# A change to a kernel

A Trainium2 kernel in Tile. Each change is traced through the code before it is run; then its result is given, and at the end why.

## The inputs

From the reference program:

~~~python
kernel_name = 'mk_adaln_ffn_d1_seqx_r4_50c2d7'
_drawn_inputs = setup_inputs
def setup_inputs(seed: int=0):
    np.random.seed(seed)
    _w = jnp.asarray
    def _rec_inputs():
        import jax
        import jax.numpy as jnp
        _rk = jax.random.key(seed)
        x = -1.394e-06 + 0.9999 * jax.random.normal(jax.random.fold_in(_rk, 1), (16, 256, 512), jnp.float32)
        _lenS = 256 - jax.random.randint(jax.random.fold_in(_rk, 7), (16,), 0, max(1, 256 // 4) + 1, jnp.int32)
        _lenS2 = 256 - jax.random.randint(jax.random.fold_in(_rk, 8), (16,), 0, max(1, 256 // 4) + 1, jnp.int32)
        cond_2048 = -0.00499425 + 1.0058 * jax.random.normal(jax.random.fold_in(_rk, 11), (16, 512), jnp.float32)
        return (x, cond_2048)
    x, cond_2048 = _rec_inputs()
    def _L0_cond_setup():
        import jax, jax.numpy as jnp
        import numpy as np
        B, T, D = (16, 128, 512)
        key = jax.random.key(seed)
        k0, k1, k2, k3 = jax.random.split(key, 4)
        scale = 1.0 / np.sqrt(D)
        return {'initial_state': jax.random.normal(k0, (B, D), jnp.float32), 'inputs': jax.random.normal(k1, (B, T, D), jnp.float32), 'W_ih': jax.random.normal(k2, (D, 3 * D), jnp.float32) * scale, 'W_hh': jax.random.normal(k3, (D, 3 * D), jnp.float32) * scale, 'b_ih': jnp.zeros((3 * D,), jnp.float32), 'b_hh': jnp.zeros((3 * D,), jnp.float32)}
    _L0_cond_all = _L0_cond_setup()
    _L0_cond_in = {k: v for k, v in _L0_cond_all.items() if k in ('W_ih', 'W_hh', 'b_ih', 'b_hh')}
    del _L0_cond_all
    def _L0_ffn_setup():
        import jax, jax.numpy as jnp
        import numpy as np
        NUM_EXPERTS = 16
        C = 1.0
        key = jax.random.key(seed)
        k1, k2, k3 = jax.random.split(key, 3)
        b, s, h = (4, 512, 512)
        return {'x': jax.random.normal(k1, (b, s, h), dtype=jnp.float32), 'router_w': jax.random.normal(k2, (h, NUM_EXPERTS), dtype=jnp.float32) * 0.02, 'router_b': jnp.zeros((NUM_EXPERTS,), dtype=jnp.float32), 'expert_w': jax.random.normal(k3, (h, h), dtype=jnp.float32) * 0.02, 'expert_b': jnp.zeros((h,), dtype=jnp.float32)}
    _L0_ffn_all = _L0_ffn_setup()
    _L0_ffn_in = {k: v for k, v in _L0_ffn_all.items() if k in ('router_w', 'router_b', 'expert_w', 'expert_b')}
    del _L0_ffn_all
    return {'x': x, 'cond_2048': cond_2048, 'L0_cond_W_ih': _L0_cond_in['W_ih'], 'L0_cond_W_hh': _L0_cond_in['W_hh'], 'L0_cond_b_ih': _L0_cond_in['b_ih'], 'L0_cond_b_hh': _L0_cond_in['b_hh'], 'L0_ffn_router_w': _L0_ffn_in['router_w'], 'L0_ffn_router_b': _L0_ffn_in['router_b'], 'L0_ffn_expert_w': _L0_ffn_in['expert_w'], 'L0_ffn_expert_b': _L0_ffn_in['expert_b']}
def setup_inputs(seed=0):
    import zlib
    import numpy as np
    out = dict(_drawn_inputs(seed))
    spreads = {'L0_cond_b_ih': (0.0, 0.8),
     'L0_cond_b_hh': (0.0, 0.8),
     'L0_ffn_router_b': (0.0, 0.8),
     'L0_ffn_expert_b': (0.0, 0.718)}
    factors = {'cond_2048': 8.0, 'L0_cond_W_hh': 4.561, 'L0_ffn_router_w': 3.627}
    for name, (base, spread) in spreads.items():
        noise = np.random.default_rng([zlib.crc32(name.encode()), seed]).standard_normal(out[name].shape)
        drawn = base * np.exp(spread * noise) if base else spread * noise
        out[name] = jnp.asarray(drawn.astype(out[name].dtype))
    for name, factor in factors.items():
        out[name] = (out[name] * factor).astype(out[name].dtype)
    return out
~~~

## The kernel

This version passes the check below.

~~~python
from contextlib import ExitStack
import concourse.bass as bass
import concourse.tile as tile
from concourse import mybir
from concourse.masks import make_identity
from concourse._compat import with_exitstack
F32 = mybir.dt.float32
BF16 = mybir.dt.bfloat16
F16 = mybir.dt.float16
I32 = mybir.dt.int32
AF = mybir.ActivationFunctionType
ALU = mybir.AluOpType
AX = mybir.AxisListType
@with_exitstack
def kernel_body(
    ctx: ExitStack,
    tc: tile.TileContext,
    x: bass.AP,
    cond: bass.AP,
    w_ih: bass.AP,
    w_hh: bass.AP,
    b_ih: bass.AP,
    b_hh: bass.AP,
    router_w: bass.AP,
    router_b: bass.AP,
    expert_w: bass.AP,
    expert_b: bass.AP,
    out: bass.AP,
):
    nc = tc.nc
    B, T, D = x.shape
    E = router_w.shape[1]
    P = 128
    QD = 32
    KC = D // P
    TG = P // B
    NG = T // TG
    TOPK = min(B * T // E, B * T)
    const = ctx.enter_context(tc.tile_pool(name="const", bufs=1))
    xs = const.tile([P, NG, D], F32, name="xs")
    ht = const.tile([P, NG, KC, P], F32, name="ht")
    HD = D // 2
    ewr = const.tile([P, KC, E + D], F32, name="ewr")
    rb = const.tile([P, E], F32, name="rb")
    lg = const.tile([P, E, NG], F32, name="lg")
    eb = const.tile([P, D], F32, name="eb")
    tot = const.tile([P, NG], F32, name="tot")
    QG = NG * E // P
    GH = P // E
    ident = const.tile([P, P], F32, name="ident")
    same_f = const.tile([P, P], F32, name="same_f")
    same_h = const.tile([P, P], F16, name="same_h")
    before_f = const.tile([P, P], F32, name="before_f")
    row_of = const.tile([P, GH], F32, name="row_of")
    ones_b = const.tile([P, B], F32, name="ones_b")
    zero = const.tile([P, QD], BF16, name="zero")
    nc.gpsimd.memset(zero, 0.0)
    def make_masks():
        make_identity(nc, ident)
        nc.gpsimd.memset(ones_b, 1.0)
        shift = GH.bit_length() - 1
        at = xs[:, NG - 7, 0:3].bitcast(I32)
        nc.gpsimd.iota(at[:, 0:1], pattern=[[0, 1]], base=0, channel_multiplier=1)
        nc.vector.tensor_single_scalar(at[:, 1:2], at[:, 0:1], shift, ALU.logical_shift_right)
        nc.vector.tensor_single_scalar(at[:, 2:3], at[:, 0:1], GH - 1, ALU.bitwise_and)
        at_f = xs[:, NG - 8, 0:3]
        nc.vector.tensor_copy(at_f, at)
        to_i = xs[:, NG - 9, 0 : 2 * P].bitcast(I32).rearrange("p (o e h) -> p o e h", o=2, h=GH)
        nc.gpsimd.iota(to_i[:, 0, :, :], pattern=[[1, E], [0, GH]], base=0, channel_multiplier=0)
        nc.gpsimd.iota(to_i[:, 1, :, :], pattern=[[0, E], [1, GH]], base=0, channel_multiplier=0)
        to = xs[:, NG - 10, 0 : 2 * P].rearrange("p (o n) -> p o n", o=2)
        nc.vector.tensor_copy(to, to_i.rearrange("p o e h -> p o (e h)"))
        nc.vector.tensor_scalar(same_f, to[:, 0, :], at_f[:, 1:2], None, ALU.is_equal)
        nc.vector.tensor_copy(same_h, same_f)
        nc.vector.tensor_scalar(before_f, to[:, 1, :], at_f[:, 2:3], None, ALU.is_gt)
        nc.vector.tensor_tensor(before_f, before_f, same_f, ALU.mult)
        nc.vector.tensor_scalar(row_of, to[:, 1, 0:GH], at_f[:, 2:3], None, ALU.is_equal)
    def begin_sums(bank):
        n = bank.shape[-1]
        for j in range(KC):
            nc.tensor.matmul(
                bank[QD * j : QD * (j + 1)],
                zero,
                zero[:, 0:E].unsqueeze(1).to_broadcast([P, n // E, E]),
                start=True,
                stop=True,
                tile_position=(0, QD * j),
            )
    late_groups = [g for g in range(NG) if g % 2 or g == NG - 2]
    def wide(g):
        return ht[:, g, :, :].rearrange("p k d -> p (k d)")
    ps_m = ctx.enter_context(tc.tile_pool(name="ps_m", bufs=2, space=bass.MemoryType.PSUM))
    def late_part(g, pe, part):
        k, h = divmod(part, 2)
        cols = slice(HD * h, HD * (h + 1))
        for j in range(KC):
            q = slice(QD * j, QD * (j + 1))
            nc.tensor.matmul(
                pe[q, cols],
                ht[:, g, k, q],
                ewr[:, k, E:][:, cols],
                start=False,
                stop=(k == KC - 1),
                tile_position=(0, QD * j),
                skip_group_check=True,
            )
    late = []
    late_sums = {}
    late_done = []
    gated = []
    def late_begin(pool, fresh=True):
        g = late_groups[len(late_done) + len(late)]
        pe = pool.tile([P, D], F32, name="pe", tag="pe")
        if fresh:
            begin_sums(pe)
        nc.scalar.copy(pe, eb)
        late.append((g, pe))
    def late_parts():
        for i, g in enumerate(late_groups):
            _, pe = late[0]
            for part in range(2 * KC):
                late_part(g, pe, part)
                if part == KC and i + 2 < len(late_groups):
                    n = (i + 2) % 5
                    late_begin(ps_m if n < 2 else late_pool[0], fresh=i < 3)
                if part == 2 * KC - 1:
                    late.pop(0)
                    late_done.append(g)
                    if gated:
                        late_sums[g] = pe
                    else:
                        nc.scalar.copy(wide(g), pe)
                yield
    late_pool = []
    parts = late_parts()
    def expert_for(n):
        for _ in range(n):
            next(parts, None)
    with (
        tc.tile_pool(name="wts", bufs=1) as wts,
        tc.tile_pool(name="xa", bufs=1) as xap,
        tc.tile_pool(name="xT", bufs=2) as xtp,
        tc.tile_pool(name="gates", bufs=1) as gp,
        tc.tile_pool(name="states", bufs=1) as sp,
        tc.tile_pool(name="ps_g", bufs=1, space=bass.MemoryType.PSUM) as ps_g,
    ):
        hs = sp.tile([P, KC, 2 * TG + 1, B], F32, name="hs")
        def slot(s):
            return 1 + (s - 1) % (2 * TG) if s else 0
        wih = wts.tile([P, KC, 3, D], F32, name="wih")
        whh = wts.tile([P, KC, 3, D], F32, name="whh")
        bias = wts.tile([P, 3, P], F32, name="bias")
        nb = wts.tile([P, P + E], F32, name="nb")
        b_raw = xs[0:2, NG - 4 : NG - 1, :]
        b_n = xs[0:1, NG - 1, :]
        b_r = xs[0:1, NG - 6, 0:E]
        c0 = xs[:, NG - 5, 0:P]
        ones = wts.tile([2, QD], F32, name="ones")
        nc.vector.memset(ones, 1.0)
        ra = [ps_g.tile([P, 2, P], F32, name=f"ra{i}") for i in range(2)]
        hn = [ps_g.tile([P, P + E], F32, name=f"hn{i}") for i in range(2)]
        zz = [ps_g.tile([P, P], F32, name=f"zz{i}") for i in range(2)]
        def quadrant(j, m=QD):
            return slice(QD * j, QD * j + m)
        def columns(ap, j):
            return ap.rearrange("p (c j i) -> p j c i", j=KC, i=QD)[:, j]
        def load_rows(dst, src, form):
            rows = src.rearrange(form, c=KC)
            for h in range(2):
                ks = slice(KC // 2 * h, KC // 2 * (h + 1))
                queues[h].dma_start(out=dst[:, ks, :], in_=rows[:, ks, :])
        xT = {}
        def load_xa(g, xa, j, qs):
            for o in range(2):
                q = QD * j + B * o
                qs[o].dma_start(
                    out=xa[q : q + B],
                    in_=x[:, g * TG + o : (g + 1) * TG : 2, j * P : (j + 1) * P],
                )
        def load_x(g, j, s):
            cols = slice(j * P, (j + 1) * P)
            nc.gpsimd.tensor_copy(xs[0:1, g, cols][:, 0:1], hs[0:1, 0, slot(s), 0:1])
            nc.sync.dma_start(out=xs[:, g, cols], in_=x[:, g * TG : (g + 1) * TG, cols])
        def new_xa():
            return xap.tile([P, TG // 2, P], F32, name="xa")
        def turn_x(g, xa, pairs=slice(0, TG // 2)):
            if g not in xT:
                xT[g] = xtp.tile([P, TG // 2, P], F32, name="xt")
            nc.vector.transpose(
                xT[g][:, pairs, :].rearrange("p q (c r) -> p q c r", c=KC),
                xa[:, pairs, :].rearrange("p q (i c) -> p q c i", c=KC),
            )
        queues = (nc.sync, nc.scalar)
        ET = mybir.EngineType
        xa0 = new_xa()
        xa1 = new_xa()
        with tc.manual_schedule(engines={ET.SP, ET.Activation, ET.Pool}):
            def load_pair(p, qs):
                for j in range(KC):
                    qs[j % 2].dma_start(
                        out=xa0[quadrant(j), p, :],
                        in_=x[:, 2 * p : 2 * p + 2, j * P : (j + 1) * P].rearrange("b o d -> o b d"),
                    )
            for i, gate in enumerate((0, 2, 1)):
                load_rows(wih[:, :, i, :], w_ih[:, gate * D : (gate + 1) * D], "(p c) n -> p c n")
            for gate in (0, 2, 1):
                load_rows(whh[:, :, gate, :], w_hh[:, gate * D : (gate + 1) * D], "(c p) n -> p c n")
            load_pair(0, (nc.gpsimd, nc.gpsimd))
            for dst, src in (
                (b_raw[0:1], b_ih.rearrange("(o g d) -> o g d", o=1, d=D)),
                (b_raw[1:2], b_hh.rearrange("(o g d) -> o g d", o=1, d=D)),
                (b_n, b_hh[2 * D :].rearrange("(o d) -> o d", o=1)),
                (b_r, router_b.rearrange("(o e) -> o e", o=1)),
            ):
                nc.gpsimd.dma_start(out=dst, in_=src)
            nc.gpsimd.memset(c0, 0.0)
            for j in range(KC):
                nc.gpsimd.dma_start(
                    out=c0[QD * j : QD * j + B, :].rearrange("b (c i) -> b c i", c=KC), in_=columns(cond, j)
                )
            load_pair(1, (nc.gpsimd, nc.gpsimd))
            for p in range(2, TG // 2):
                load_pair(p, (nc.sync, nc.sync))
            for j in range(KC):
                load_xa(1, xa1, j, (nc.sync, nc.sync))
            nc.sync.dma_start(out=ewr[:, :, E:], in_=expert_w.rearrange("(c p) n -> p c n", c=KC))
            nc.sync.dma_start(out=ewr[:, :, 0:E], in_=router_w.rearrange("(c p) n -> p c n", c=KC))
            nc.sync.dma_start(out=eb, in_=expert_b.rearrange("(o d) -> o d", o=1).to_broadcast([P, D]))
            nc.sync.dma_start(out=rb, in_=router_b.rearrange("(o e) -> o e", o=1).to_broadcast([P, E]))
        def biases(i):
            for dst, rows in (
                (ra[i][:, 0, :], b_raw[:, 0, :]),
                (ra[i][:, 1, :], b_raw[0:1, 2, :]),
                (hn[i][:, 0:P], b_n),
                (hn[i][:, P:], b_r),
                (zz[i], b_raw[:, 1, :]),
            ):
                for j in range(KC):
                    nc.tensor.matmul(
                        dst[quadrant(j)],
                        ones[0 : rows.shape[0]],
                        columns(rows, j) if rows.shape[-1] == D else rows,
                        start=False,
                        stop=True,
                        tile_position=(0, QD * j),
                        skip_group_check=True,
                    )
        turned = gp.tile([P, P], F32, name="nT")
        def of_step(ap, odd):
            return ap.rearrange("p (c q b) -> p c q b", q=2, b=B)[:, :, odd, :]
        def gather(g):
            n = TG - 1 if g == NG - 1 else TG
            at = slot(g * TG + 1)
            for k in range(KC):
                nc.gpsimd.tensor_copy(
                    ht[:, g, k, :].rearrange("p (b t) -> p b t", t=TG)[:, :, 0:n],
                    hs[:, k, at : at + n, :].rearrange("p t b -> p b t"),
                )
        def less_max(g, l):
            mx = gp.tile([P, 1], F32, name="mx")
            nc.vector.tensor_reduce(mx, l, AX.X, ALU.max)
            nc.vector.tensor_scalar(lg[:, :, g], l, mx, None, ALU.subtract)
        def logits(g, pl):
            for k in range(KC):
                for j in range(KC):
                    nc.tensor.matmul(
                        pl[quadrant(j)],
                        ht[:, g, k, quadrant(j)],
                        ewr[:, k, 0:E],
                        start=False,
                        stop=(k == KC - 1),
                        tile_position=(0, QD * j),
                        skip_group_check=True,
                    )
        pes = {}
        def expert(g, unit):
            quarter, k = divmod(unit, KC)
            if unit == 0:
                pes[g] = [ps_m.tile([P, D], F32, name="pe", tag="pe")[:, 0:n] for n in (E + HD, HD)]
            pe = pes[g][quarter // 2]
            w = pe.shape[-1] // 2
            at = w * (quarter % 2)
            src = at + (E + HD) * (quarter // 2)
            for j in range(KC):
                nc.tensor.matmul(
                    pe[quadrant(j), at : at + w],
                    ht[:, g, k, quadrant(j)],
                    ewr[:, k, src : src + w],
                    start=(k == 0),
                    stop=(k == KC - 1),
                    tile_position=(0, QD * j),
                )
        def expert_done(g):
            l = gp.tile([P, E], F32, name="l")
            nc.vector.tensor_tensor(l, pes[g][0][:, 0:E], rb, ALU.add)
            less_max(g, l)
            for h, pe in enumerate(pes[g]):
                d = slice(HD * h, HD * (h + 1))
                nc.vector.tensor_tensor(wide(g)[:, d], pe if h else pe[:, E:], eb[:, d], ALU.add)
        def preset(p):
            nc.scalar.copy(ra[p % 2], bias[:, 0:2, :])
            nc.scalar.copy(hn[p % 2], nb)
            nc.scalar.copy(zz[p % 2], bias[:, 2, :])
        def x_part(p, k, z):
            g, pair = divmod(p, TG // 2)
            lhs = xT[g][:, pair, QD * k : QD * (k + 1)]
            for j in range(KC):
                q = quadrant(j)
                dst, rhs = (
                    (zz[p % 2][q], columns(wih[:, k, 2, :], j))
                    if z
                    else (ra[p % 2][q], columns(wih[:, k, 0:2, :].rearrange("p g d -> p (g d)"), j))
                )
                nc.tensor.matmul(
                    dst, lhs, rhs, start=False, stop=(k == KC - 1), tile_position=(0, QD * j), skip_group_check=True
                )
        def h_part(s, gate, ks):
            p, odd = divmod(s, 2)
            m = QD if odd else B
            dst, gate_ = {"r": (ra[p % 2][:, 0, :], 0), "z": (zz[p % 2], 1), "n": (hn[p % 2][:, 0:P], 2)}[gate]
            for k in ks:
                lhs = hs[:, k, slot(s) - odd : slot(s) + 1, :].rearrange("p t b -> p (t b)")
                for j in range(KC):
                    nc.tensor.matmul(
                        dst[quadrant(j, m)],
                        lhs,
                        columns(whh[:, k, gate_, :], j),
                        start=False,
                        stop=(k == KC - 1),
                        tile_position=(0, QD * j),
                        skip_group_check=True,
                    )
        idle = ps_m.tile([P, D], F32, name="idle", tag="pe")
        def keep_clock(n):
            for _ in range(n):
                begin_sums(idle)
        with tc.manual_schedule(engines={ET.PE, ET.DVE}):
            for i in range(2):
                for bank in (ra[i].rearrange("p g d -> p (g d)"), hn[i], zz[i]):
                    begin_sums(bank)
            keep_clock(16)
            turn_x(0, xa0, slice(0, 1))
            for z in (False, True):
                for k in range(KC):
                    x_part(0, k, z)
            keep_clock(2)
            biases(1)
            biases(0)
            keep_clock(2)
            nc.vector.tensor_copy(bias[:, 0:2, :], ra[1])
            nc.vector.tensor_copy(nb, hn[1])
            nc.vector.tensor_copy(bias[:, 2, :], zz[1])
            turn_x(0, xa0, slice(1, 2))
            for z in (False, True):
                for k in range(KC):
                    x_part(1, k, z)
            nc.vector.transpose(turned, c0)
            nc.vector.tensor_copy(hs[:, :, 0, :], of_step(turned, 0))
        make_masks()
        xa_next = xa1
        first, second = range(KC // 2), range(KC // 2, KC)
        def deferred(g):
            return g in late_groups
        with tc.manual_schedule(engines={ET.PE, ET.Activation, ET.DVE, ET.Pool, ET.SP}):
            units = []
            for s in range(T):
                p, odd = divmod(s, 2)
                g, c = divmod(s, TG)
                for ks in (first, second):
                    h_part(s, "r", ks)
                    h_part(s, "n", ks)
                h_part(s, "z", range(KC))
                if g and c == 0:
                    gather(g - 1)
                    if not deferred(g - 1):
                        units = [(g - 1, unit) for unit in range(16)]
                apart = g and c < 2 and deferred(g - 1)
                if 2 <= s < T - 2:
                    n_ra = 2 if apart else 3
                    for k in range(n_ra, KC) if odd else range(n_ra):
                        x_part(p + 1, k, False)
                    if odd:
                        for k in range(KC):
                            x_part(p + 1, k, True)
                if apart and c == 0:
                    logits(g - 1, hn[(p + 1) % 2][:, P:])
                elif not apart:
                    for _ in range(2 if c == TG - 2 else 1):
                        if units:
                            expert(*units.pop(0))
                r = gp.tile([P, P], F32, name="r")
                nc.scalar.activation(r, ra[p % 2][:, 0, :], AF.Sigmoid)
                halves = [
                    (half, slice(QD * ks[0], QD * (ks[-1] + 1)), slice(ks[0], ks[-1] + 1))
                    for half, ks in enumerate((first, second))
                ]
                t, n, nT, zT = (
                    [gp.tile([P, P // 2], F32, name=f"{name}{half}") for half in range(2)]
                    for name in ("t", "n", "nT", "zT")
                )
                u, v = (
                    [gp.tile([P, KC // 2, B], F32, name=f"{name}{half}") for half in range(2)]
                    for name in ("u", "v")
                )
                zs = gp.tile([P, P], F32, name="zs")
                for half, cols, ks in halves:
                    nc.vector.tensor_tensor(t[half], r[:, cols], hn[p % 2][:, cols], ALU.mult)
                for half, cols, ks in halves:
                    nc.vector.tensor_tensor(t[half], t[half], ra[p % 2][:, 1, cols], ALU.add)
                for half, cols, ks in halves:
                    nc.scalar.activation(n[half], t[half], AF.Tanh)
                nc.scalar.activation(zs, zz[p % 2], AF.Sigmoid)
                def turn_n(half):
                    nc.vector.transpose(nT[half], n[half])
                def turn_z(half):
                    nc.vector.transpose(zT[half], zs[:, halves[half][1]])
                def less_n(half):
                    nc.vector.tensor_tensor(
                        u[half], hs[:, halves[half][2], slot(s), :], of_step(nT[half], odd), ALU.subtract
                    )
                def by_z(half):
                    nc.vector.tensor_tensor(v[half], u[half], of_step(zT[half], odd), ALU.mult)
                def plus_n(half):
                    nc.vector.tensor_tensor(
                        hs[:, halves[half][2], slot(s + 1), :], v[half], of_step(nT[half], odd), ALU.add
                    )
                for f, half in (
                    (turn_n, 0), (turn_n, 1), (less_n, 0), (turn_z, 0), (less_n, 1),
                    (by_z, 0), (plus_n, 0), (turn_z, 1), (by_z, 1), (plus_n, 1),
                ):
                    f(half)
                if odd and p + 2 < T // 2:
                    preset(p + 2)
                if s == 1:
                    turn_x(0, xa0, slice(2, TG // 2))
                if apart and c == 0:
                    less_max(g - 1, hn[(p + 1) % 2][:, P:])
                if g > 1 and c == TG - 1 and not deferred(g - 2):
                    expert_done(g - 2)
                if c == 3 and g + 1 < NG:
                    turn_x(g + 1, xa_next)
                if c < KC:
                    load_x(g, c, s)
                elif g + 2 < NG:
                    if c == KC:
                        xa_next = new_xa()
                    j = c - KC
                    nc.gpsimd.tensor_copy(xa_next[quadrant(j), 0, 0:1], hs[quadrant(j), 0, slot(s), 0:1])
                    load_xa(g + 2, xa_next, j, (nc.sync, nc.sync))
                if s == T - 2:
                    gather(NG - 1)
                if s in (T - 6, T - 4):
                    late_begin(ps_m)
            old, new = slice(0, NG - 1), slice(NG - 1, NG)
            def softmax(gs):
                nc.vector.reciprocal(tot[:, gs], tot[:, gs])
                n = gs.stop - gs.start
                nc.vector.tensor_tensor(
                    lg[:, :, gs], lg[:, :, gs], tot[:, gs].unsqueeze(1).to_broadcast([P, E, n]), ALU.mult
                )
            def exp_sum(gs):
                nc.scalar.activation(lg[:, :, gs], lg[:, :, gs], AF.Exp)
                nc.vector.tensor_reduce(tot[:, gs], lg[:, :, gs].rearrange("p e g -> p g e"), AX.X, ALU.add)
            nc.vector.tensor_copy(
                ht[:, NG - 1, :, :].rearrange("p k (b t) -> p k b t", t=TG)[:, :, :, TG - 1], hs[:, :, slot(T), :]
            )
            logits(NG - 1, hn[(T // 2) % 2][:, P:])
            expert_for(4)
            exp_sum(old)
            less_max(NG - 1, hn[(T // 2) % 2][:, P:])
            softmax(old)
            exp_sum(new)
            softmax(new)
    with (
        tc.tile_pool(name="route", bufs=1) as rt,
        tc.tile_pool(name="work", bufs=2) as wk,
        tc.tile_pool(name="ps_s", bufs=1, space=bass.MemoryType.PSUM) as ps_s,
        tc.tile_pool(name="ps_c", bufs=1, space=bass.MemoryType.PSUM) as ps_c,
        tc.tile_pool(name="ps_n", bufs=1, space=bass.MemoryType.PSUM) as ps_n,
        tc.tile_pool(name="ps_e", bufs=3, space=bass.MemoryType.PSUM) as ps_e,
    ):
        late_pool.append(ps_e)
        sT = rt.tile([P, QG * P], F32, name="sT")
        ge = rt.tile([P, QG * P], BF16, name="ge")
        at_least = rt.tile([P, QG * P], F32, name="at_least")
        by_row = lambda ap: ap.rearrange("p (q b t) -> p b q t", q=QG, b=B)
        by_step = lambda ap: ap.rearrange("p b (q t) -> p b q t", q=QG)
        def count(at, name):
            cnt = wk.tile([P, 1], F16, name=name)
            with nc.allow_low_precision("whole numbers up to a row's length, exact in float16"):
                nc.vector.tensor_scalar(
                    ge, sT, at.bitcast(F32), None, ALU.is_ge, ALU.add, accum_out=cnt
                )
            return cnt
        def by_bits(known, high, low, counts, meanwhile):
            below = (1 << low) - 1
            cand = wk.tile([P, 1], I32, name="cand")
            nc.vector.memset(cand, known | 1 << high)
            for bit in range(high, low - 1, -1):
                cnt = count(cand, "cnt")
                n = counts[:, bit - low : bit - low + 1]
                nc.tensor.matmul(n, same_h, cnt, start=True, stop=True)
                meanwhile(bit)
                off = wk.tile([P, 1], I32, name="off")
                nc.vector.tensor_scalar(off, n, float(TOPK), float(1 << bit), ALU.is_lt, ALU.mult)
                nxt = wk.tile([P, 1], I32, name="cand")
                if bit == low and not below:
                    nc.vector.tensor_tensor(nxt, cand, off, ALU.bitwise_xor)
                else:
                    nc.vector.scalar_tensor_tensor(
                        nxt, cand, 1 << (bit - 1) if bit > low else below, off,
                        ALU.bitwise_or, ALU.bitwise_xor,
                    )
                cand = nxt
            return cand
        def above(counts):
            n = counts.shape[-1]
            too_few = rt.tile([P, n], F32, name="too_few")
            nc.vector.tensor_copy(too_few, counts)
            nc.vector.scalar_tensor_tensor(too_few, too_few, float(TOPK), too_few, ALU.is_lt, ALU.mult)
            room = rt.tile([P, 1], F32, name="room")
            nc.vector.tensor_reduce(room, too_few, AX.X, ALU.max)
            nc.vector.tensor_scalar(room, room, -1.0, float(TOPK), ALU.mult, ALU.add)
            return room
        def sum_weights(q, pg):
            nc.tensor.matmul(pg[:, q, :], at_least[:, q * P : (q + 1) * P], row_of, start=True, stop=True)
        def gate_of(pg):
            gate = rt.tile([P, NG], F32, name="gate")
            nc.vector.tensor_copy(
                gate.rearrange("p (h q) -> p h q", q=QG), pg.rearrange("p q h -> p h q")
            )
            return gate
        def store(g, sums, gate):
            nc.vector.scalar_tensor_tensor(
                xs[:, g, :], sums, gate[:, g : g + 1], xs[:, g, :], ALU.mult, ALU.add
            )
            nc.sync.dma_start(out=out[:, g * TG : (g + 1) * TG, :], in_=xs[:, g, :])
        HIGH, LOW, KNOWN = 27, 11, 3 << 28
        NTOP = 8
        flag = rt.tile([1, 1], I32, name="flag")
        order = rt.tile([P, NTOP], F32, name="order")
        for i in range(NTOP):
            nc.gpsimd.memset(order[:, i : i + 1], float(i + 1))
        with tc.manual_schedule(engines={ET.PE, ET.Activation, ET.DVE}):
            ps = ps_s.tile([P, QG, P], F32, name="ps", tag="s")
            ps_last = ps_n.tile([P, P], F32, name="ps_last", tag="n")
            lg_f = lg.rearrange("p e g -> p (e g)")
            for q in range(QG - 1):
                nc.tensor.transpose(ps[:, q, :], lg_f[:, q :: QG], ident)
            nc.tensor.transpose(ps_last, lg_f[:, QG - 1 :: QG], ident)
            nc.scalar.copy(sT[:, 0 : (QG - 1) * P], ps[:, 0 : QG - 1, :].rearrange("p q n -> p (q n)"))
            nc.vector.tensor_copy(sT[:, (QG - 1) * P :], ps_last)
            counts = ps_c.tile([P, HIGH - LOW + 1], F32, name="counts")
            top = by_bits(KNOWN, HIGH, LOW, counts, lambda bit: expert_for(2 + bit % 2))
            nc.vector.scalar_tensor_tensor(at_least, sT, top.bitcast(F32), sT, ALU.is_le, ALU.mult)
            most = rt.tile([P, NTOP], F32, name="most")
            nc.vector.max(out=most, in_=at_least)
            spread = rt.tile([P, GH, NTOP], F32, name="spread")
            nc.vector.tensor_tensor(
                spread,
                row_of.unsqueeze(2).to_broadcast([P, GH, NTOP]),
                most.unsqueeze(1).to_broadcast([P, GH, NTOP]),
                ALU.mult,
            )
            expert_for(2)
            all_most = ps_n.tile([P, GH * NTOP], F32, name="all_most", tag="n")
            nc.tensor.matmul(all_most, same_f, spread.rearrange("p h n -> p (h n)"), start=True, stop=True)
            expert_for(3)
            room = above(counts)
            nc.vector.max(out=most, in_=all_most)
            kth = rt.tile([P, 1], F32, name="kth")
            nc.vector.scalar_tensor_tensor(
                order, order, room, most, ALU.is_equal, ALU.mult, accum_out=kth
            )
            pg = ps_s.tile([P, QG, GH], F32, name="pg", tag="s")
            for q in range(QG):
                part = slice(q * P, (q + 1) * P)
                nc.vector.scalar_tensor_tensor(at_least[:, part], sT[:, part], kth, sT[:, part], ALU.is_ge, ALU.mult)
                sum_weights(q, pg)
                if q % 2:
                    expert_for(1)
            gate = gate_of(pg)
            gated.append(True)
            for i, g in enumerate([g for g in range(NG) if g not in late_groups] + late_groups):
                while g in late_groups and g not in late_done:
                    expert_for(1)
                store(g, late_sums.get(g, wide(g)), gate)
                if i == NG - 4:
                    n = ps_n.tile([P, 1], F32, name="n", tag="n")
                    nc.tensor.matmul(n, same_h, count(kth, "cnt"), start=True, stop=True)
                    wrong = wk.tile([P, 1], F16, name="wrong")
                    nc.vector.tensor_scalar(wrong, n, float(TOPK), None, ALU.not_equal)
                    n_wrong = ps_n.tile([1, 1], F32, name="n_wrong", tag="n")
                    nc.tensor.matmul(n_wrong, wrong, wrong, start=True, stop=True)
                    nc.vector.tensor_copy(flag, n_wrong)
        again = nc.values_load(flag, min_val=0, max_val=P)
        with tc.If(again > 0):
            keep = rt.tile([P, B, QG * TG], F32, name="keep")
            nc.gpsimd.memset(keep, 1.0)
            nc.gpsimd.memset(keep[:, :, 0:1], 0.0)
            for g in range(NG):
                nc.sync.dma_start(out=xs[:, g, :], in_=x[:, g * TG : (g + 1) * TG, :])
            counts = ps_c.tile([P, 30], F32, name="counts")
            kth = by_bits(0, 29, 0, counts, lambda bit: None).bitcast(F32)
            eq = rt.tile([P, B, QG * TG], F32, name="eq")
            nc.vector.tensor_scalar(by_step(eq), by_row(sT), kth, None, ALU.is_equal)
            rank = rt.tile([P, B, QG * TG], F32, name="rank")
            nc.vector.tensor_tensor_scan(
                rank.rearrange("p b t -> p (b t)"),
                keep.rearrange("p b t -> p (b t)"),
                eq.rearrange("p b t -> p (b t)"),
                0.0,
                ALU.mult,
                ALU.add,
            )
            row = rt.tile([P, B], F32, name="row")
            nc.vector.tensor_scalar(row, rank[:, :, QG * TG - 1], -1.0, None, ALU.mult)
            upto = rt.tile([P, B], F32, name="upto")
            nc.vector.tensor_tensor_scan(upto, ones_b, row, 0.0, ALU.mult, ALU.add)
            nc.vector.tensor_tensor(upto, upto, row, ALU.subtract)
            n_first = ps_n.tile([P, B], F32, name="n_first", tag="n")
            nc.tensor.matmul(n_first, before_f, row, start=True, stop=False)
            nc.tensor.matmul(n_first, same_f, upto, start=False, stop=True)
            nc.vector.scalar_tensor_tensor(at_least, sT, kth, sT, ALU.is_ge, ALU.mult)
            nc.vector.tensor_tensor(rank, rank, eq, ALU.mult)
            last = rt.tile([P, B], F32, name="last")
            nc.vector.tensor_scalar(last, n_first, above(counts), 0.0, ALU.add, ALU.max)
            nc.vector.tensor_tensor(
                rank, rank, last.unsqueeze(2).to_broadcast([P, B, QG * TG]), ALU.is_le
            )
            pg = ps_s.tile([P, QG, GH], F32, name="pg", tag="s")
            for q in range(QG):
                nc.vector.tensor_tensor(
                    by_row(at_least)[:, :, q, :], by_step(rank)[:, :, q, :], by_row(at_least)[:, :, q, :], ALU.mult
                )
                sum_weights(q, pg)
            gate = gate_of(pg)
            for g in range(NG):
                sums = wide(g)
                if g in late_sums:
                    sums = ps_e.tile([P, D], F32, name="pe", tag="pe")
                    begin_sums(sums)
                    nc.scalar.copy(sums, eb)
                    for part in range(2 * KC):
                        late_part(g, sums, part)
                store(g, sums, gate)
_INS = [
    "x", "cond_2048", "L0_cond_W_ih", "L0_cond_W_hh", "L0_cond_b_ih", "L0_cond_b_hh",
    "L0_ffn_router_w", "L0_ffn_router_b", "L0_ffn_expert_w", "L0_ffn_expert_b",
]
_OUTS = [((16, 256, 512), "float32")]
def kernel(**inputs):
    import numpy as _np
    import concourse.bacc as _bacc
    import concourse.tile as _tile
    from concourse import mybir as _mybir
    from concourse.bass_utils import run_bass_kernel_spmd as _run
    nc = _bacc.Bacc("TRN2", target_bir_lowering=False, num_devices=1)
    arrays, args = {}, []
    for name in _INS:
        a = _np.ascontiguousarray(inputs[name])
        arrays[f"in_{name}_dram"] = a
        args.append(nc.dram_tensor(f"in_{name}_dram", a.shape, _mybir.dt.from_np(a.dtype), kind="ExternalInput").ap())
    for i, (shape, dtype) in enumerate(_OUTS):
        dt = _mybir.dt.from_np(_np.dtype(dtype))
        args.append(nc.dram_tensor(f"out_{i}_dram", shape, dt, kind="ExternalOutput").ap())
    with _tile.TileContext(nc) as tc:
        kernel_body(tc, *args)
    r = _run(nc, [arrays], core_ids=[0])
    got = tuple(r.results[0][f"out_{i}_dram"] for i in range(len(_OUTS)))
    return got[0]
~~~

## The check

Each version is built for the chip and then run in the instruction-level simulator with its race detector on. The run must end, and the outputs must be finite and agree with the reference within bounds. A version can fail by a data race, a semaphore race, a deadlock, NaN or inf, wrong values, a read of memory that it has not written, or a refusal by the build. The simulator fills memory that was never written with NaN and refuses most reads of bytes that still belong to an earlier tile. Tile gives a tile its slot at its first write; tiles of one tag take their slots in the order in which the code first writes them, while other ready work may be reordered; a deadlock over slots is found when the kernel is built.

## Change 1, to the kernel above

~~~diff
--- before.py
+++ after.py
@@ -41,7 +41,6 @@
     ht = const.tile([P, NG, KC, P], F32, name="ht")
     HD = D // 2
     ewr = const.tile([P, KC, E + D], F32, name="ewr")
-    rb = const.tile([P, E], F32, name="rb")
     lg = const.tile([P, E, NG], F32, name="lg")
     eb = const.tile([P, D], F32, name="eb")
     tot = const.tile([P, NG], F32, name="tot")
@@ -86,7 +85,8 @@
                 stop=True,
                 tile_position=(0, QD * j),
             )
-    late_groups = [g for g in range(NG) if g % 2 or g == NG - 2]
+    early_groups = [0, 1, 2] + [g for g in range(KC, NG - KC) if g % KC < 2]
+    late_groups = [g for g in range(NG) if g not in early_groups]
     def wide(g):
         return ht[:, g, :, :].rearrange("p k d -> p (k d)")
     ps_m = ctx.enter_context(tc.tile_pool(name="ps_m", bufs=2, space=bass.MemoryType.PSUM))
@@ -150,15 +150,17 @@
         wih = wts.tile([P, KC, 3, D], F32, name="wih")
         whh = wts.tile([P, KC, 3, D], F32, name="whh")
         bias = wts.tile([P, 3, P], F32, name="bias")
-        nb = wts.tile([P, P + E], F32, name="nb")
+        nb = wts.tile([P, 2 * P], F32, name="nb")
         b_raw = xs[0:2, NG - 4 : NG - 1, :]
         b_n = xs[0:1, NG - 1, :]
         b_r = xs[0:1, NG - 6, 0:E]
         c0 = xs[:, NG - 5, 0:P]
         ones = wts.tile([2, QD], F32, name="ones")
         nc.vector.memset(ones, 1.0)
+        ones_r = xs[0:1, NG - 6, P : 2 * P]
+        nc.vector.memset(ones_r, 1.0)
         ra = [ps_g.tile([P, 2, P], F32, name=f"ra{i}") for i in range(2)]
-        hn = [ps_g.tile([P, P + E], F32, name=f"hn{i}") for i in range(2)]
+        hn = [ps_g.tile([P, 2 * P], F32, name=f"hn{i}") for i in range(2)]
         zz = [ps_g.tile([P, P], F32, name=f"zz{i}") for i in range(2)]
         def quadrant(j, m=QD):
             return slice(QD * j, QD * j + m)
@@ -226,7 +228,6 @@
             nc.sync.dma_start(out=ewr[:, :, E:], in_=expert_w.rearrange("(c p) n -> p c n", c=KC))
             nc.sync.dma_start(out=ewr[:, :, 0:E], in_=router_w.rearrange("(c p) n -> p c n", c=KC))
             nc.sync.dma_start(out=eb, in_=expert_b.rearrange("(o d) -> o d", o=1).to_broadcast([P, D]))
-            nc.sync.dma_start(out=rb, in_=router_b.rearrange("(o e) -> o e", o=1).to_broadcast([P, E]))
         def biases(i):
             for dst, rows in (
                 (ra[i][:, 0, :], b_raw[:, 0, :]),
@@ -236,10 +237,11 @@
                 (zz[i], b_raw[:, 1, :]),
             ):
                 for j in range(KC):
+                    router = dst.shape[-1] == P and rows.shape[-1] == E
                     nc.tensor.matmul(
-                        dst[quadrant(j)],
-                        ones[0 : rows.shape[0]],
-                        columns(rows, j) if rows.shape[-1] == D else rows,
+                        dst[quadrant(j, E if router else QD)],
+                        rows if router else ones[0 : rows.shape[0]],
+                        ones_r if router else columns(rows, j),
                         start=False,
                         stop=True,
                         tile_position=(0, QD * j),
@@ -256,50 +258,69 @@
                     ht[:, g, k, :].rearrange("p (b t) -> p b t", t=TG)[:, :, 0:n],
                     hs[:, k, at : at + n, :].rearrange("p t b -> p b t"),
                 )
-        def less_max(g, l):
-            mx = gp.tile([P, 1], F32, name="mx")
-            nc.vector.tensor_reduce(mx, l, AX.X, ALU.max)
-            nc.vector.tensor_scalar(lg[:, :, g], l, mx, None, ALU.subtract)
-        def logits(g, pl):
-            for k in range(KC):
-                for j in range(KC):
+        def logits(pl, ks, groups=range(KC), t=slice(0, TG)):
+            by_t = lambda ap: ap.rearrange("p (b t) -> p b t", t=TG)[:, :, t]
+            for k in ks:
+                for g in groups:
+                    q = quadrant(g % KC, E)
+                    n = slice(0, P) if t == slice(0, TG) else None
                     nc.tensor.matmul(
-                        pl[quadrant(j)],
-                        ht[:, g, k, quadrant(j)],
+                        pl[q, n] if n else by_t(pl[q]),
                         ewr[:, k, 0:E],
+                        ht[:, g, k, n] if n else by_t(ht[:, g, k, :]),
                         start=False,
                         stop=(k == KC - 1),
-                        tile_position=(0, QD * j),
+                        tile_position=(0, QD * (g % KC)),
                         skip_group_check=True,
                     )
+        def last_logits(pl):
+            j = KC - 1
+            for k in range(KC):
+                nc.tensor.matmul(
+                    pl[quadrant(j, E)].rearrange("p (b t) -> p b t", t=TG)[:, :, TG - 1],
+                    ewr[:, k, 0:E],
+                    hs[:, k, slot(T), :],
+                    start=False,
+                    stop=(k == KC - 1),
+                    tile_position=(0, QD * j),
+                    skip_group_check=True,
+                )
+        def less_max(h, pl):
+            l = gp.tile([P, KC, QD], F32, name="l")
+            nc.vector.transpose(l.rearrange("p c e -> p (c e)"), pl)
+            mx = gp.tile([P, KC], F32, name="mx")
+            nc.vector.tensor_reduce(mx, l[:, :, 0:E], AX.X, ALU.max)
+            nc.vector.tensor_tensor(
+                lg[:, :, KC * h : KC * (h + 1)],
+                l[:, :, 0:E].rearrange("p c e -> p e c"),
+                mx.unsqueeze(1).to_broadcast([P, E, KC]),
+                ALU.subtract,
+            )
         pes = {}
         def expert(g, unit):
             quarter, k = divmod(unit, KC)
-            if unit == 0:
-                pes[g] = [ps_m.tile([P, D], F32, name="pe", tag="pe")[:, 0:n] for n in (E + HD, HD)]
-            pe = pes[g][quarter // 2]
-            w = pe.shape[-1] // 2
-            at = w * (quarter % 2)
-            src = at + (E + HD) * (quarter // 2)
+            if unit % 8 == 0:
+                pes[g] = ps_m.tile([P, D], F32, name="pe", tag="pe")[:, 0:HD]
+            at = P * (quarter % 2)
             for j in range(KC):
                 nc.tensor.matmul(
-                    pe[quadrant(j), at : at + w],
+                    pes[g][quadrant(j), at : at + P],
                     ht[:, g, k, quadrant(j)],
-                    ewr[:, k, src : src + w],
+                    ewr[:, k, E + P * quarter : E + P * (quarter + 1)],
                     start=(k == 0),
                     stop=(k == KC - 1),
                     tile_position=(0, QD * j),
                 )
-        def expert_done(g):
-            l = gp.tile([P, E], F32, name="l")
-            nc.vector.tensor_tensor(l, pes[g][0][:, 0:E], rb, ALU.add)
-            less_max(g, l)
-            for h, pe in enumerate(pes[g]):
-                d = slice(HD * h, HD * (h + 1))
-                nc.vector.tensor_tensor(wide(g)[:, d], pe if h else pe[:, E:], eb[:, d], ALU.add)
+        def expert_done(g, half):
+            d = slice(HD * half, HD * (half + 1))
+            to = xs[:, NG - 4, :] if g == 0 else wide(g)
+            nc.vector.tensor_tensor(to[:, d], pes[g], eb[:, d], ALU.add)
+        def with_logits(p):
+            return p % (KC * TG // 2) == 1 or p == T // 2 - 2
         def preset(p):
             nc.scalar.copy(ra[p % 2], bias[:, 0:2, :])
-            nc.scalar.copy(hn[p % 2], nb)
+            n = 2 * P if with_logits(p) else P
+            nc.scalar.copy(hn[p % 2][:, 0:n], nb[:, 0:n])
             nc.scalar.copy(zz[p % 2], bias[:, 2, :])
         def x_part(p, k, z):
             g, pair = divmod(p, TG // 2)
@@ -338,7 +359,7 @@
             for i in range(2):
                 for bank in (ra[i].rearrange("p g d -> p (g d)"), hn[i], zz[i]):
                     begin_sums(bank)
-            keep_clock(16)
+            keep_clock(22)
             turn_x(0, xa0, slice(0, 1))
             for z in (False, True):
                 for k in range(KC):
@@ -359,10 +380,10 @@
         make_masks()
         xa_next = xa1
         first, second = range(KC // 2), range(KC // 2, KC)
-        def deferred(g):
-            return g in late_groups
         with tc.manual_schedule(engines={ET.PE, ET.Activation, ET.DVE, ET.Pool, ET.SP}):
-            units = []
+            units = [(g, unit) for g in early_groups for unit in range(16)]
+            n_units = len(units)
+            done = None
             for s in range(T):
                 p, odd = divmod(s, 2)
                 g, c = divmod(s, TG)
@@ -372,22 +393,29 @@
                 h_part(s, "z", range(KC))
                 if g and c == 0:
                     gather(g - 1)
-                    if not deferred(g - 1):
-                        units = [(g - 1, unit) for unit in range(16)]
-                apart = g and c < 2 and deferred(g - 1)
                 if 2 <= s < T - 2:
-                    n_ra = 2 if apart else 3
-                    for k in range(n_ra, KC) if odd else range(n_ra):
+                    for k in range(3, KC) if odd else range(3):
                         x_part(p + 1, k, False)
                     if odd:
                         for k in range(KC):
                             x_part(p + 1, k, True)
-                if apart and c == 0:
-                    logits(g - 1, hn[(p + 1) % 2][:, P:])
-                elif not apart:
-                    for _ in range(2 if c == TG - 2 else 1):
-                        if units:
-                            expert(*units.pop(0))
+                apart = g and g % KC == 0 and c < 2
+                taken = done
+                done = None
+                if apart:
+                    logits(hn[(p + 1) % 2][:, P:], (2 * c, 2 * c + 1), range(g - KC, g))
+                else:
+                    while units and n_units - len(units) < s - TG + 1:
+                        g_, unit = units.pop(0)
+                        expert(g_, unit)
+                        if unit % 8 == 7:
+                            done = (g_, unit // 8)
+                            break
+                if s == T - 2:
+                    gather(NG - 1)
+                    logits(hn[0][:, P:], range(KC), range(NG - KC, NG - 1))
+                if s == T - 1:
+                    logits(hn[0][:, P:], range(KC), range(NG - 1, NG), slice(0, TG - 1))
                 r = gp.tile([P, P], F32, name="r")
                 nc.scalar.activation(r, ra[p % 2][:, 0, :], AF.Sigmoid)
                 halves = [
@@ -433,10 +461,12 @@
                     preset(p + 2)
                 if s == 1:
                     turn_x(0, xa0, slice(2, TG // 2))
-                if apart and c == 0:
-                    less_max(g - 1, hn[(p + 1) % 2][:, P:])
-                if g > 1 and c == TG - 1 and not deferred(g - 2):
-                    expert_done(g - 2)
+                if apart and odd:
+                    less_max(g // KC - 1, hn[(p + 1) % 2][:, P:])
+                    if g == KC:
+                        nc.gpsimd.tensor_copy(wide(0), xs[:, NG - 4, :])
+                if taken:
+                    expert_done(*taken)
                 if c == 3 and g + 1 < NG:
                     turn_x(g + 1, xa_next)
                 if c < KC:
@@ -447,11 +477,9 @@
                     j = c - KC
                     nc.gpsimd.tensor_copy(xa_next[quadrant(j), 0, 0:1], hs[quadrant(j), 0, slot(s), 0:1])
                     load_xa(g + 2, xa_next, j, (nc.sync, nc.sync))
-                if s == T - 2:
-                    gather(NG - 1)
                 if s in (T - 6, T - 4):
                     late_begin(ps_m)
-            old, new = slice(0, NG - 1), slice(NG - 1, NG)
+            old, new = slice(0, NG - KC), slice(NG - KC, NG)
             def softmax(gs):
                 nc.vector.reciprocal(tot[:, gs], tot[:, gs])
                 n = gs.stop - gs.start
@@ -461,13 +489,13 @@
             def exp_sum(gs):
                 nc.scalar.activation(lg[:, :, gs], lg[:, :, gs], AF.Exp)
                 nc.vector.tensor_reduce(tot[:, gs], lg[:, :, gs].rearrange("p e g -> p g e"), AX.X, ALU.add)
+            last_logits(hn[0][:, P:])
             nc.vector.tensor_copy(
                 ht[:, NG - 1, :, :].rearrange("p k (b t) -> p k b t", t=TG)[:, :, :, TG - 1], hs[:, :, slot(T), :]
             )
-            logits(NG - 1, hn[(T // 2) % 2][:, P:])
             expert_for(4)
             exp_sum(old)
-            less_max(NG - 1, hn[(T // 2) % 2][:, P:])
+            less_max(NG // KC - 1, hn[0][:, P:])
             softmax(old)
             exp_sum(new)
             softmax(new)
@@ -542,14 +570,15 @@
         for i in range(NTOP):
             nc.gpsimd.memset(order[:, i : i + 1], float(i + 1))
         with tc.manual_schedule(engines={ET.PE, ET.Activation, ET.DVE}):
-            ps = ps_s.tile([P, QG, P], F32, name="ps", tag="s")
+            ps = ps_s.tile([P, KC, P], F32, name="ps", tag="s")
             ps_last = ps_n.tile([P, P], F32, name="ps_last", tag="n")
             lg_f = lg.rearrange("p e g -> p (e g)")
-            for q in range(QG - 1):
-                nc.tensor.transpose(ps[:, q, :], lg_f[:, q :: QG], ident)
-            nc.tensor.transpose(ps_last, lg_f[:, QG - 1 :: QG], ident)
-            nc.scalar.copy(sT[:, 0 : (QG - 1) * P], ps[:, 0 : QG - 1, :].rearrange("p q n -> p (q n)"))
-            nc.vector.tensor_copy(sT[:, (QG - 1) * P :], ps_last)
+            for c in range(KC - 1):
+                nc.tensor.transpose(ps[:, c, :], lg_f[:, c :: KC], ident)
+            nc.tensor.transpose(ps_last, lg_f[:, KC - 1 :: KC], ident)
+            by_block = sT.rearrange("p (q c i) -> p c q i", q=QG, c=KC)
+            nc.scalar.copy(by_block[:, 0 : KC - 1], ps[:, 0 : KC - 1, :].rearrange("p c (q i) -> p c q i", q=QG))
+            nc.vector.tensor_copy(by_block[:, KC - 1], ps_last.rearrange("p (q i) -> p q i", q=QG))
             counts = ps_c.tile([P, HIGH - LOW + 1], F32, name="counts")
             top = by_bits(KNOWN, HIGH, LOW, counts, lambda bit: expert_for(2 + bit % 2))
             nc.vector.scalar_tensor_tensor(at_least, sT, top.bitcast(F32), sT, ALU.is_le, ALU.mult)
~~~

### Trace

**Step 1. The hunks, in order.**
- `rb` and its DMA go. `early_groups` is added and `late_groups` is redefined.
- `nb` and `hn` grow to 2·P columns. `ones_r` is added in xs row NG-6, columns 128:256.
- `biases` puts the router bias with experts on partitions (`rows` stationary, `ones_r` moving).
- `logits` is transposed and takes k and group subsets. `last_logits` is new. `less_max` transposes out of PSUM.
- `expert` allocates one `pe` tile per half (`unit % 8 == 0`). `expert_done(g, half)` writes half a group, into xs row NG-4 for group 0.
- `preset` copies 128 or 256 columns. `keep_clock` goes to 22.
- The loop has one long list `units`, with `done` and `taken`. `gather(NG - 1)` moves ahead of the gates.
- The `exp_sum`/`softmax` slices change, and the routing transposes are regrouped by `c`.

**Step 2. Group lists.** NG = 32, KC = 4, TG = 8. `early_groups` is 0, 1, 2, then 4, 5, 8, 9, 12, 13, 16, 17, 20, 21, 24, 25: 15 groups and 240 units. `late_groups` has 17 members, as before, ending 27 to 31. The late ring still has the same number of trips.

**Step 3. Is PSUM still large enough?** `hn` is 256·4 = 1 KiB, one bank each. ra, hn and zz use six banks and `ps_m` two, so eight. `begin_sums(hn)` uses n = 256, and 256/16 = 16 repeats cover all columns. `ps` of [P, 4, 128] fp32 is 2 KiB, one bank, as before. SBUF growth is under 1 KiB and the printed lines give no usable total, so no sum is taken.

**Step 4. Are the bias operands legal and written?** For the router row, the output is `dst[quadrant(j, E)]`, 16 partitions by 128; the stationary operand is [1, 16] and the moving one [1, 128]. `ones_r` is set by `nc.vector.memset(ones_r, 1.0)`, disjoint from `b_r` at columns 0:16. `make_masks` uses rows NG-7 to NG-10, so it does not touch row 26. Partitions 16 to 31 of each quadrant hold the zeros from `begin_sums`. `nb` copies all of them, so the later 32-row transpose reads written data.

**Step 5. Do the logits find their bias?** At s = 32 (p = 16), `logits` writes `hn[1]`, which belongs to pair 17. `preset(17)` ran at s = 31, and 17 % 16 == 1 makes it copy 256 columns. s = 33 adds k = 2, 3, and `less_max` reads in that step, before pair 17 starts at s = 34. For the end, pair 126 is preset at s = 249 with `p == T // 2 - 2`, and `hn[0]` is free of h_part after s = 253. That indexing holds.

**Step 6. Unit schedule by hand.** The condition is `n_units - len(units) < s - TG + 1`.
- s = 8: 0 < 1, so unit 0 of group 0 is issued; `pes[0]` becomes tile A.
- s = 9 to 14: one unit each.
- s = 15: 7 < 8, so unit 7 is issued, `done = (0, 0)`, break.
- s = 16: g = 2 and 2 % 4 is not 0, so `apart` is false. `taken = (0, 0)`. 8 < 9, so `expert(0, 8)` runs.

**Step 7. Which tile does `expert_done(0, 0)` read at s = 16?** `expert(0, 8)` has `unit % 8 == 0`, so it executes `pes[g] = ps_m.tile(...)[:, 0:HD]`, and `pes[0]` is now tile B. `if taken: expert_done(*taken)` comes later in the same iteration. Its operand is `pes[g]`, looked up at that moment, hence tile B. Tile A's 256 finished columns are never read.

What has tile B received by then? Unit 8 gives quarter 2, k = 0, `at = P * (2 % 2) = 0`. The matmuls write columns 0:128 only. `expert_done` reads all of `pes[g]`, columns 0:256. Columns 128:256 of tile B are first written by unit 12, at s = 20. No line writes them earlier; `begin_sums` is not called on this tile.

**Step 8. Could the old contents of that slot make the read harmless?** Tag `pe` in `ps_m` has two slots. `idle` took one and tile A the other; B reuses one of them. The bytes in columns 128:256 were last written as `idle` or as tile A. Those bytes still belong to an earlier tile, and the simulator refuses such a read. Tile's dependency tracking follows program order, so unit 12 cannot be moved ahead of this read. The finding does not depend on the schedule.

**Step 9. Does the half write also damage its own source?** For group 1, units 0 to 7 run at s = 24 to 31. At s = 32 `apart` holds, so no new tile is made and `expert_done(1, 0)` reads the right one. It writes `wide(1)[:, 0:256]`, which is `ht[:, 1, 0:2, :]`. Units 8 to 15 start at s = 34 and use `ht[:, g, k, quadrant(j)]` for k = 0 to 3. Their k = 0, 1 operands are now expert results, not states. This gives finite wrong values for group 1, and for other early groups likewise; only group 0 is diverted to xs.

**Step 10. The moved gather.** At s = 254, `gather(NG - 1)` has n = 7 and at = slot(249), so it reads states 249 to 255. State 255 is written by `plus_n` of that same iteration (`slot(s + 1)`), which is issued afterwards. slot(255) = 15 still holds state 239. In the passing code the gather stood after `plus_n`. Token t = 6 of group 31 therefore gets stale data: wrong again, but later.

**Step 11. Routing layout.** For fixed c, column `c :: KC` of `lg_f` runs over (e, g // 4), giving 16·8 = 128 rows, so row = 8e + h as `same_f` expects. Block c has 128 columns (q, i), scattered to q·128 + c·32 + i. This matches token order b·8 + t with q as the outer block. Group g = 4h + c with quadrant j as `l`'s partition block needs a check: `l[p, c, e]` is the 32×32 block transpose, so partition 32q + i, block c holds expert e of group slot c only where the block's own rows are read. DVE transposes each block independently, and the Trainium skill's "VectorE: DVE Perf Modes" page gives a grid of independently transposed 32×32 blocks. Row quadrant c, column block q thus lands in partitions of quadrant c, column block q. So partition 32c + i, block q holds group 4h + c, token 32q + i. That is what the by-block scatter undoes: transposed column 32c + i taken at block q goes to q·128 + c·32 + i. The regrouping is consistent.

**Step 12. Weighing.** Three faults stand. The read in step 7 comes first, at s = 16, and is certain: half of the PSUM operand was not written under the new tile. The overwrite of `ht` (from s = 32) and the early gather (s = 254) would only show in the final comparison. No build refusal or slot cycle was found before that: tile A has no reader left, so its slot frees. The forecast is a refused read of another tile's bytes in `expert_done(0, 0)`.

Verdict before the run: it reads memory that it has not written, or goes out of bounds (chance of passing: 2 in 100).

### Result

The version read memory that it had not written, or went out of bounds.

~~~text
RuntimeError: Attempt to read data for psum tensor pe_2100 (id: 9) accessed memory that's potentially conflicting with
  - idle_161 (line 354, id: 7)
~~~

## Trying a fix

Step 7 found it: pe_2100 is group 0's second-half tile, its unwritten columns lying in idle_161's slot. The repair keeps both half tiles and finishes a group after unit 15, before another tile is requested. That also mends step 9; moving the last gather back mends step 10.

~~~diff
--- before.py
+++ after.py
@@ -301,9 +301,9 @@
             quarter, k = divmod(unit, KC)
             if unit % 8 == 0:
-                pes[g] = ps_m.tile([P, D], F32, name="pe", tag="pe")[:, 0:HD]
+                pes.setdefault(g, []).append(ps_m.tile([P, D], F32, name="pe", tag="pe")[:, 0:HD])
             at = P * (quarter % 2)
             for j in range(KC):
                 nc.tensor.matmul(
-                    pes[g][quadrant(j), at : at + P],
+                    pes[g][-1][quadrant(j), at : at + P],
                     ht[:, g, k, quadrant(j)],
                     ewr[:, k, E + P * quarter : E + P * (quarter + 1)],
@@ -312,8 +312,9 @@
                     tile_position=(0, QD * j),
                 )
-        def expert_done(g, half):
-            d = slice(HD * half, HD * (half + 1))
+        def expert_done(g):
             to = xs[:, NG - 4, :] if g == 0 else wide(g)
-            nc.vector.tensor_tensor(to[:, d], pes[g], eb[:, d], ALU.add)
+            for half, pe in enumerate(pes[g]):
+                d = slice(HD * half, HD * (half + 1))
+                nc.vector.tensor_tensor(to[:, d], pe, eb[:, d], ALU.add)
         def with_logits(p):
             return p % (KC * TG // 2) == 1 or p == T // 2 - 2
@@ -401,5 +402,4 @@
                             x_part(p + 1, k, True)
                 apart = g and g % KC == 0 and c < 2
-                taken = done
                 done = None
                 if apart:
@@ -409,9 +409,8 @@
                         g_, unit = units.pop(0)
                         expert(g_, unit)
-                        if unit % 8 == 7:
-                            done = (g_, unit // 8)
+                        if unit == 15:
+                            done = g_
                             break
                 if s == T - 2:
-                    gather(NG - 1)
                     logits(hn[0][:, P:], range(KC), range(NG - KC, NG - 1))
                 if s == T - 1:
@@ -466,6 +465,6 @@
                     if g == KC:
                         nc.gpsimd.tensor_copy(wide(0), xs[:, NG - 4, :])
-                if taken:
-                    expert_done(*taken)
+                if done is not None:
+                    expert_done(done)
                 if c == 3 and g + 1 < NG:
                     turn_x(g + 1, xa_next)
@@ -478,4 +477,6 @@
                     nc.gpsimd.tensor_copy(xa_next[quadrant(j), 0, 0:1], hs[quadrant(j), 0, slot(s), 0:1])
                     load_xa(g + 2, xa_next, j, (nc.sync, nc.sync))
+                if s == T - 2:
+                    gather(NG - 1)
                 if s in (T - 6, T - 4):
                     late_begin(ps_m)
~~~

Both halves are complete when read, and all 16 units of a group precede its overwrite. Both slots of `pe` stay held until `expert_done`, traced before the next group's tile; the last group ends at s = 247, before `late_begin` at s = 250. Groups 4, 8 and so on finish after their logits. Nothing is added to SBUF or PSUM. The remaining risk is the untested logits layout, which recounts consistently. Chance of passing: 85 in 100.

The patched version passed the check.

The run confirms that the refusal is gone and the outputs agree; the patched version was not run on a chip. The patch cures the fault, and the hunks for steps 9 and 10 were not tested alone. It gives up the one-step delay of `expert_done` and the early release of a first half's slot. Handing the tile itself through `done` would mend step 7, but leave step 9.

## Why change 1 failed

The deciding rule is the checker's stated refusal to read bytes that still belong to an earlier tile. Before the change both tiles of a group were made at `unit == 0`, kept in one list, and read only after the group's last unit. The overwrite of `ht` breaks a second rule: an input must stay until its last reader. The early gather breaks a third: a copy must follow in program order the write it needs.

By the code a chip would be harmed too: group 0's first half would receive one partial product and leftover columns, and the finished sums would be lost. Not run.

The trace in hindsight. The forecast before the first run was right. Step 7 decided it, with the unit timing from step 6. Step 8 left open whether the slot was that of `idle` or of tile A; the message settles it as `idle`.

Step 11 has false words. "block c holds expert e of group slot c": block c holds token block c, and the group slot is the partition quadrant. "goes to q·128 + c·32 + i": in that step's own naming (c quadrant, q token block) the place is c·128 + q·32 + i. The layout is still consistent, and the patched version passes with it.

The faults of steps 9 and 10 recount correctly, but no run showed either alone. The patched version has neither: results wait for unit 15, and the last gather again follows `plus_n`.

To carry over. When a change allocates a new tile per part under one dictionary key and defers the read by a loop step, run the loop across the rebinding and check which tile the name holds at the read and which of its columns are written. Check also that a result stored over its own input waits for the last part that reads that input.
